# A change to a kernel

A Trainium2 kernel in raw Bass. Each change is traced through the code before it is run; then its result is given, and at the end why.

## The inputs

From the reference program:

~~~python
kernel_name = 'mk_dlrm_tower_d1_rec_r8_f508f8'
~~~

The reference program's inputs, by name, type and shape:

~~~text
r_dense_features: float32 [512, 128]
ids: int32 [512, 26]
tbl_0: float32 [12500, 128]
tbl_1: float32 [1000, 128]
tbl_2: float32 [12500, 128]
tbl_3: float32 [125000, 128]
tbl_4: float32 [12500, 128]
tbl_5: float32 [12500, 128]
tbl_6: float32 [12500, 128]
tbl_7: float32 [1000, 128]
tbl_8: float32 [12500, 128]
tbl_9: float32 [1250, 128]
tbl_10: float32 [1000, 128]
tbl_11: float32 [12500, 128]
tbl_12: float32 [12500, 128]
tbl_13: float32 [1000, 128]
tbl_14: float32 [1000, 128]
tbl_15: float32 [1000, 128]
tbl_16: float32 [1250, 128]
tbl_17: float32 [1000, 128]
tbl_18: float32 [1250, 128]
tbl_19: float32 [12500, 128]
tbl_20: float32 [1000, 128]
tbl_21: float32 [1000, 128]
tbl_22: float32 [1250, 128]
tbl_23: float32 [1000, 128]
tbl_24: float32 [1000, 128]
tbl_25: float32 [1000, 128]
W_top1: float32 [607, 512]
b_top1: float32 [512]
W_top2: float32 [512, 256]
b_top2: float32 [256]
W_top3: float32 [256, 1]
~~~

## The kernel

This version passes the check below.

~~~python
import concourse.bass as bass
from concourse import mybir
from contextlib import ExitStack
P = 128
BATCH = 512
TILES = BATCH // P
DIM = 128
TABLES = 26
FEATURES = TABLES + 1
H1, H2 = 512, 256
ROWS = [12500, 1000, 12500, 125000, 12500, 12500, 12500, 1000, 12500, 1250, 1000, 12500, 12500,
        1000, 1000, 1000, 1250, 1000, 1250, 12500, 1000, 1000, 1250, 1000, 1000, 1000]
ONEHOT = [15, 20, 21, 22, 23, 24, 25]
OH_PARTS = 125
KEPT_RUNS = [(16, 1, 0), (21, 6, 1)]
MAX_CHUNKS = 10
PIECE = MAX_CHUNKS // 2
RAW_SLOTS = 3
PIECE_SLOTS = 2
PAIR_LOADS_PER_PIECE = 4
OH_SLOTS = 4
GROUPS = [[17, 18, 19, 20], [12, 13, 14, 15], [8, 9, 10, 11], [4, 5, 6, 7], [0, 1, 2, 3]]
GPT = len(GROUPS)
GATHER_SLOTS = 3
SPG = 4
QUAD = 32
MOVING = FEATURES + 1
QUARTERS = 4
QG = P // SPG // QUARTERS
QCOLS = P // QUARTERS
GSTRIDE = 128
KT = (FEATURES + 3) // 4
ET_SLOTS = TILES - 1
NK = [min(KT, FEATURES - KT * q) for q in range(4)]
BIAS_ROW = 3 * QUAD + FEATURES
DENSE2 = DIM + FEATURES * TABLES // 2
def chunks(i):
    return ROWS[ONEHOT[i]] // OH_PARTS
def pair_row(g):
    return DIM + g * TABLES - g * (g - 1) // 2
def build(nc, dense, ids, tables, w1, b1, w2, b2, w3, out):
    fp32, f32r, i32 = mybir.dt.float32, mybir.dt.float32r, mybir.dt.int32
    ALU, ACT = mybir.AluOpType, mybir.ActivationFunctionType
    NOH = len(ONEHOT)
    PIECES = 2 * NOH
    NGROUPS = GPT * TILES
    first_chunk = [sum(chunks(j) for j in range(i)) for i in range(NOH + 1)]
    ctx = ExitStack()
    with ctx:
        def sb(name, shape, dt=fp32):
            return ctx.enter_context(nc.sbuf_tensor(name, shape, dt))
        def ps(name, shape, dt=fp32):
            return ctx.enter_context(nc.psum_tensor(name, shape, dt))
        def sem(name):
            return ctx.enter_context(nc.semaphore(name))
        ident = sb("ident", [P, P])
        ids_i = sb("ids_i", [P, TILES, TABLES], i32)
        ids_f = sb("ids_f", [P, TILES, TABLES])
        ids_bc = sb("ids_bc", [P, 2, BATCH], mybir.dt.float16)
        rowid = {c: sb(f"rowid{c}", [P, c]) for c in sorted({chunks(i) for i in range(NOH)})}
        dense_sb = sb("dense_sb", [P, TILES, DIM])
        gathered = sb("gathered", [P, GATHER_SLOTS, 4, DIM])
        et_hi = sb("et_hi", [P, ET_SLOTS, P * QUAD], f32r)
        et_lo = sb("et_lo", [P, ET_SLOTS, P * MOVING], f32r)
        keep_hi = sb("keep_hi", [P, NOH, P], f32r)
        keep_lo = sb("keep_lo", [P, NOH, P], f32r)
        tab_raw = sb("tab_raw", [P, RAW_SLOTS, PIECE * DIM])
        tab_hi = sb("tab_hi", [P, PIECE_SLOTS, PIECE * DIM], f32r)
        tab_lo = sb("tab_lo", [P, PIECE_SLOTS, PIECE * DIM], f32r)
        onehot = sb("onehot", [P, OH_SLOTS, BATCH], f32r)
        dense_hi = sb("dense_hi", [P, 2, P], f32r)
        dense_lo = sb("dense_lo", [P, 2, P], f32r)
        w_raw = sb("w_raw", [P, KT, H1])
        w_mask = sb("w_mask", [P, KT])
        w1_hi = sb("w1_hi", [P, KT + 1, H1], f32r)
        w1_lo = sb("w1_lo", [P, KT + 1, H1], f32r)
        w2_hi = sb("w2_hi", [P, H1 // P, H2], f32r)
        w2_lo = sb("w2_lo", [P, H1 // P, H2], f32r)
        w3_bc = sb("w3_bc", [P, H2])
        g_raw = sb("g_raw", [P, 2, KT, QCOLS])
        g_hi = sb("g_hi", [P, KT, P], f32r)
        g_lo = sb("g_lo", [P, KT, P], f32r)
        h1_sb = sb("h1_sb", [P, H1])
        h1t_hi = sb("h1t_hi", [P, H1 // P, P], f32r)
        h1t_lo = sb("h1t_lo", [P, H1 // P, P], f32r)
        y = sb("y", [P, TILES])
        gram_ps = ps("gram_ps", [P, 4 * 512])
        trans_ps = ps("trans_ps", [P, 2, 512])
        mlp_ps = ps("mlp_ps", [P, H1])
        misc_ps = ps("misc_ps", [P, 512])
        ids_in = sem("ids_in")
        dense_in = sem("dense_in")
        tab_in = [sem(f"tab_in{s}") for s in range(RAW_SLOTS)]
        above_in = sem("above_in")
        below_in = sem("below_in")
        w1_dense_in = sem("w1_dense_in")
        w2_in = sem("w2_in")
        small_in = sem("small_in")
        gather_in = [sem(f"gather_in{s}") for s in range(GATHER_SLOTS)]
        ident_zero = sem("ident_zero")
        pool_consts = sem("pool_consts")
        dve_consts = sem("dve_consts")
        ids_f_ready = sem("ids_f_ready")
        ids_ps_ready = sem("ids_ps_ready")
        ids_bc_ready = sem("ids_bc_ready")
        tab_hi_ready = sem("tab_hi_ready")
        tab_lo_ready = sem("tab_lo_ready")
        onehot_ready = sem("onehot_ready")
        chunk_done = sem("chunk_done")
        oh_done = sem("oh_done")
        oh_copied = sem("oh_copied")
        kept_hi_back = sem("kept_hi_back")
        kept_lo_back = sem("kept_lo_back")
        w_sum_ready = sem("w_sum_ready")
        w_hi_ready = sem("w_hi_ready")
        w_lo_ready = sem("w_lo_ready")
        trans_ready = sem("trans_ready")
        trans_hi_done = sem("trans_hi_done")
        trans_lo_done = sem("trans_lo_done")
        gram_ready = sem("gram_ready")
        moved_act = sem("moved_act")
        moved_dve = sem("moved_dve")
        g_hi_ready = sem("g_hi_ready")
        g_lo_ready = sem("g_lo_ready")
        h1_ready = sem("h1_ready")
        h1_relu = sem("h1_relu")
        h1t_ready = sem("h1t_ready")
        h1t_hi_ready = sem("h1t_hi_ready")
        h1t_lo_ready = sem("h1t_lo_ready")
        h2_ready = sem("h2_ready")
        y_ready = sem("y_ready")
        y_out = sem("y_out")
        def f32(ap):
            return ap.bitcast(fp32)
        def et_cols(et, t, f0, n):
            return et[:, t % ET_SLOTS, :].rearrange("p (n f) -> p f n", n=P)[:, f0:f0 + n, :]
        def et_feature(et, f):
            return et[:, :, :].rearrange("p t (n f) -> p t n f", n=P)[:, :, :, f]
        def et_stationary(t, j):
            return et_hi[:, t % ET_SLOTS, j * P:(j + 1) * P]
        def gram_block(s, q, nk, u):
            v = gram_ps[QUAD * s:QUAD * s + FEATURES, (u % 2) * QG * GSTRIDE:(u % 2 + 1) * QG * GSTRIDE]
            v = v.rearrange("p (j c) -> p c j", c=GSTRIDE)
            c0 = s * MOVING + KT * q
            return v[:, c0:c0 + nk, :]
        def g_block(s, q, nk, u):
            v = g_raw[QUAD * q:QUAD * q + FEATURES, u % 2, 0:nk, :].rearrange("p k (j s) -> p k s j", s=SPG)
            return v[:, :, s, :]
        def quarter(g, u):
            return g[:, :, u * QCOLS:(u + 1) * QCOLS]
        w1_dense_a = h1_sb[:, :]
        w1_dense_b = tab_raw[:, RAW_SLOTS - 1, 0:H1]
        b2_row = tab_raw[0:1, 0, 0:H2]
        ones_row = tab_raw[0:1, 1, 0:P]
        above_loads, below_loads = [], []
        for f in range(FEATURES - 1):
            q, k = divmod(f + 1, KT)
            r = pair_row(f) - k
            above_loads.append((w_raw[QUAD * q + f::QUAD, :, :],
                                w1[r:r + (4 - q) * KT, :].rearrange("(a k) n -> a k n", k=KT)))
        for g in range(FEATURES - 1):
            q, k = divmod(g, KT)
            below_loads.append((w_raw[QUAD * q + g + 1:QUAD * q + FEATURES, k, :],
                                w1[pair_row(g):pair_row(g) + FEATURES - 1 - g, :]))
        below_loads.append((w_raw[BIAS_ROW:BIAS_ROW + 1, KT - 1, :], b1.rearrange("(a n) -> a n", a=1)))
        STAGES = ["dense"] + list(range(KT)) + ["w2"]
        w2_raw = w_raw[:, 0:2, :].rearrange("p a n -> p (a n)").rearrange("p (c n) -> p c n", n=H2)
        block = ctx.enter_context(nc.Block())
        @block.sync
        def _(sp):
            sp.dma_start(ids_i[:, :, :], ids.rearrange("(p t) s -> p t s", t=TILES)).then_inc(ids_in, 16)
            def load_piece(n):
                i, h = n // 2, n % 2
                c = chunks(i) // 2
                if n >= RAW_SLOTS:
                    sp.wait_ge(tab_lo_ready, n - RAW_SLOTS + 1)
                src = tables[ONEHOT[i]].rearrange("(p c) d -> p (c d)", p=OH_PARTS)
                src = src[:, h * c * DIM:(h + 1) * c * DIM]
                sp.dma_start(tab_raw[0:OH_PARTS, n % RAW_SLOTS, 0:c * DIM], src).then_inc(tab_in[n % RAW_SLOTS], 16)
            load_piece(0)
            sp.dma_start(w1_dense_a, w1[0:DIM, :]).then_inc(w1_dense_in, 16)
            sp.dma_start(w1_dense_b, w1[DENSE2:DENSE2 + DIM, :]).then_inc(w1_dense_in, 16)
            load_piece(1)
            sp.dma_start(dense_sb[:, :, :], dense.rearrange("(p t) d -> p t d", t=TILES)).then_inc(dense_in, 16)
            sp.dma_start(w3_bc[:, :], w3.rearrange("a b -> (a b)").partition_broadcast(P)).then_inc(small_in, 16)
            sp.wait_ge(w_sum_ready, 1)
            load_piece(2)
            sp.wait_ge(dve_consts, 1)
            def load_pairs(a, b):
                for n in range(a, min(b, len(above_loads) + len(below_loads))):
                    if n < len(above_loads):
                        sp.dma_start(*above_loads[n]).then_inc(above_in, 16)
                    else:
                        if n == len(above_loads):
                            sp.wait_ge(above_in, 16 * n)
                        sp.dma_start(*below_loads[n - len(above_loads)]).then_inc(below_in, 16)
            for n in range(RAW_SLOTS, PIECES):
                a = (n - RAW_SLOTS) * PAIR_LOADS_PER_PIECE
                load_pairs(a, a + PAIR_LOADS_PER_PIECE)
                load_piece(n)
            load_pairs(a + PAIR_LOADS_PER_PIECE, len(above_loads) + len(below_loads))
            sp.wait_ge(tab_lo_ready, PIECES)
            sp.dma_start(b2_row, b2.rearrange("(a n) -> a n", a=1)).then_inc(small_in, 16)
            sp.wait_ge(w_lo_ready, STAGES.index(1) + 1)
            sp.dma_start(w2_raw, w2.rearrange("(c p) n -> p c n", p=P)).then_inc(w2_in, 16)
            sp.wait_ge(y_ready, TILES)
            sp.dma_start(out.rearrange("(p t) a -> p (t a)", t=TILES), y[:, :]).then_inc(y_out, 16)
            sp.wait_ge(y_out, 16)
        @block.gpsimd
        def _(pool):
            pool.memset(ident[:, :], 0.0).then_inc(ident_zero, 1)
            pool.memset(g_raw[:, :, KT - 1, :], 0.0).then_inc(ident_zero, 1)
            for c, r in rowid.items():
                pool.iota(r[:, :], pattern=[[1, c]], base=0, channel_multiplier=c,
                          allow_small_or_imprecise_dtypes=True).then_inc(pool_consts, 1)
            pool.memset(w_mask[:, :], 2.0).then_inc(ident_zero, 1)
            pool.wait_ge(ident_zero, 3)
            pool.affine_select(out=ident[:, :], in_=ident[:, :], compare_op=ALU.not_equal, fill=1.0, base=0,
                               pattern=[[-1, P]], channel_multiplier=1).then_inc(pool_consts, 1)
            pool.affine_select(out=g_raw[:, :, KT - 1, :], in_=g_raw[:, :, KT - 1, :], compare_op=ALU.not_equal,
                               fill=0.5, base=-BIAS_ROW, pattern=[[0, 2], [0, QCOLS]], channel_multiplier=1)\
                .then_inc(pool_consts, 1)
            for q in range(4):
                m = w_mask[:, 0:NK[q]]
                if q > 0:
                    pool.wait_ge(pool_consts, len(rowid) + 2 + q)
                pool.affine_select(out=m, in_=m, compare_op=ALU.not_equal, fill=0.0, base=-(QUAD + KT) * q,
                                   pattern=[[-1, NK[q]]], channel_multiplier=1).then_inc(pool_consts, 1)
            pool.wait_ge(ids_in, 16)
            for n in range(NGROUPS):
                t, fs = n // GPT, GROUPS[n % GPT]
                if n >= GATHER_SLOTS:
                    pool.wait_ge(trans_ready, n - GATHER_SLOTS + 1)
                for f in fs:
                    if f > 0:
                        pool.indirect_dma_start(
                            out=gathered[:, n % GATHER_SLOTS, f - fs[0], :], out_offset=None, in_=tables[f - 1],
                            in_offset=bass.IndirectOffsetOnAxis(ap=ids_i[:, t, f - 1:f], axis=0),
                        ).then_inc(gather_in[n % GATHER_SLOTS], 16)
        CONSTS = len(rowid) + 2 + 4
        gather_need, gather_count = [], [0] * GATHER_SLOTS
        for n in range(NGROUPS):
            gather_count[n % GATHER_SLOTS] += 16 * sum(f > 0 for f in GROUPS[n % GPT])
            gather_need.append(gather_count[n % GATHER_SLOTS])
        order = [("weights", "dense")]
        order += [("ids", 0), ("split", 0), ("onehots", 0)]
        n, clock = 0, 9.0
        for piece in range(PIECES):
            if piece % 2 == 0 and piece // 2 + 1 < NOH:
                order.append(("ids", piece // 2 + 1))
            order.append(("piece", piece))
            if piece + 1 < PIECES:
                order += [("split", piece + 1), ("onehots", piece + 1)]
            if piece % 2 == 1:
                order.append(("copy", piece // 2))
            clock += 2.2
            if clock > 4 + 4.2 * (n + 1):
                order.append(("group", n))
                n, clock = n + 1, clock + 0.6
            if piece >= 2 * NOH - 2:
                a = 4 * (piece - 2 * NOH + 2)
                order += [("weights", k) for k in range(a, min(a + 4, KT))]
        def groups(upto):
            nonlocal n
            order.extend(("group", m) for m in range(n, upto))
            n = max(n, upto)
        def grams(t, *us):
            for u in us:
                order.append(("gram", t, u))
                if u > 0:
                    order.append(("gram_split", t, u - 1))
            if us[-1] == QUARTERS - 1:
                order.append(("gram_split", t, u))
        groups(8)
        grams(0, 0, 1)
        groups(9)
        grams(0, 2, 3)
        order += [("weights", "w2"), ("kept",)]
        groups(10)
        order += [("mlp1", 0)]
        grams(1, 0)
        order += [("h1t", 0)]
        grams(1, 1, 2, 3)
        groups(12)
        order += [("mlp2", 0), ("mlp1", 1), ("group", 12), ("h1t", 1), ("group", 13), ("mlp2", 1), ("group", 14)]
        n = 15
        grams(2, 0, 1, 2, 3)
        groups(16)
        order += [("mlp1", 2)]
        groups(17)
        order += [("h1t", 2)]
        groups(18)
        order += [("mlp2", 2)]
        groups(20)
        grams(3, 0, 1, 2, 3)
        order += [("mlp1", 3), ("h1t", 3), ("mlp2", 3)]
        @block.tensor
        def _(pe):
            def broadcast_ids(i):
                if i == 0:
                    pe.wait_ge(ids_f_ready, 1)
                    pe.wait_ge(pool_consts, CONSTS)
                else:
                    pe.wait_ge(ids_bc_ready, i)
                for t in range(TILES):
                    s = ONEHOT[i]
                    last = nc.tensor.transpose(misc_ps[:, t * P:(t + 1) * P],
                                               ids_f[:, t, s:s + 1].broadcast_to([P, P]), ident[:, :])
                last.then_inc(ids_ps_ready, 1)
            def piece(n):
                i, h = n // 2, n % 2
                C = chunks(i)
                bank = (i % 2) * 1024
                if h == 0 and i >= 2:
                    pe.wait_ge(oh_copied, i - 1)
                pe.wait_ge(tab_lo_ready, n + 1)
                for c in range(h * C // 2, (h + 1) * C // 2):
                    x = first_chunk[i] + c
                    pe.wait_ge(onehot_ready, x + 1)
                    cc = c - h * C // 2
                    for part, src in enumerate((tab_hi, tab_lo)):
                        last = nc.tensor.matmul(gram_ps[:, bank + part * 512:bank + (part + 1) * 512],
                                                src[0:OH_PARTS, n % PIECE_SLOTS, cc * DIM:(cc + 1) * DIM],
                                                onehot[0:OH_PARTS, x % OH_SLOTS, :],
                                                start=(c == 0), stop=(c == C - 1))
                    last.then_inc(chunk_done, 1)
            def group(n):
                t, fs = n // GPT, GROUPS[n % GPT]
                if n == 0:
                    pe.wait_ge(dense_in, 16)
                if n >= 2:
                    pe.wait_ge(trans_lo_done, n - 1)
                pe.wait_ge(gather_in[n % GATHER_SLOTS], gather_need[n])
                for a, f in enumerate(fs):
                    src = gathered[:, n % GATHER_SLOTS, a, :] if f > 0 else dense_sb[:, t, :]
                    last = nc.tensor.transpose(trans_ps[:, n % 2, a * P:(a + 1) * P], src, ident[:, :])
                last.then_inc(trans_ready, 1)
            def gram(t, u):
                if (t, u) == (0, 0):
                    pe.wait_ge(oh_copied, NOH)
                    pe.wait_ge(dve_consts, 2)
                elif QUARTERS * t + u >= 2:
                    pe.wait_ge(moved_act, QUARTERS * t + u - 1)
                    pe.wait_ge(moved_dve, QUARTERS * t + u - 1)
                if u == 0:
                    pe.wait_ge(trans_lo_done, GPT * (t + 1))
                if t == TILES - 1 and u == 0:
                    pe.wait_ge(kept_hi_back, 1)
                    pe.wait_ge(kept_lo_back, 1)
                for jj in range(QG):
                    j = u * QG + jj
                    a = (u % 2) * QG * GSTRIDE + jj * GSTRIDE
                    dst = gram_ps[:, a:a + SPG * MOVING]
                    his = et_stationary(t, j).rearrange("p (s f) -> p s f", f=QUAD)[:, :, 0:MOVING]
                    los = et_lo[:, t % ET_SLOTS, j * SPG * MOVING:(j + 1) * SPG * MOVING]
                    nc.tensor.matmul(dst.rearrange("p (s f) -> p s f", f=MOVING), et_stationary(t, j), his,
                                     start=True, stop=False)
                    last = nc.tensor.matmul(dst, et_stationary(t, j), los, start=False, stop=True)
                last.then_inc(gram_ready, 1)
            def mlp1(t):
                if t == 0:
                    pe.wait_ge(w_lo_ready, KT + 1)
                else:
                    pe.wait_ge(h1_relu, t)
                parts = [(dense_hi[:, t % 2, :], dense_lo[:, t % 2, :], KT)]
                parts += [(g_hi[:, k, :], g_lo[:, k, :], k) for k in range(KT)]
                for n, (hi, lo, k) in enumerate(parts):
                    if n == 1:
                        pe.wait_ge(g_lo_ready, QUARTERS * (t + 1))
                    nc.tensor.matmul(mlp_ps[:, :], hi, w1_hi[:, k, :], start=(n == 0), stop=False)
                    nc.tensor.matmul(mlp_ps[:, :], hi, w1_lo[:, k, :], start=False, stop=False)
                    last = nc.tensor.matmul(mlp_ps[:, :], lo, w1_hi[:, k, :], start=False, stop=(n == KT))
                last.then_inc(h1_ready, 1)
            def h1t(t):
                if t == 0:
                    pe.wait_ge(ids_bc_ready, NOH)
                else:
                    pe.wait_ge(y_ready, t)
                pe.wait_ge(h1_relu, t + 1)
                for c in range(H1 // P):
                    last = nc.tensor.transpose(misc_ps[:, c * P:(c + 1) * P], h1_sb[:, c * P:(c + 1) * P], ident[:, :])
                last.then_inc(h1t_ready, 1)
            def mlp2(t):
                if t == 0:
                    pe.wait_ge(small_in, 32)
                    pe.wait_ge(dve_consts, 4)
                    pe.wait_ge(w_lo_ready, len(STAGES))
                h2_ps = misc_ps[:, 0:H2]
                pe.wait_ge(h1t_lo_ready, t + 1)
                nc.tensor.matmul(h2_ps, ones_row, b2_row, start=True, stop=False)
                for c in range(H1 // P):
                    nc.tensor.matmul(h2_ps, h1t_hi[:, c, :], w2_hi[:, c, :], start=False, stop=False)
                    nc.tensor.matmul(h2_ps, h1t_hi[:, c, :], w2_lo[:, c, :], start=False, stop=False)
                    last = nc.tensor.matmul(h2_ps, h1t_lo[:, c, :], w2_hi[:, c, :], start=False,
                                            stop=(c == H1 // P - 1))
                last.then_inc(h2_ready, 1)
            steps = {"ids": broadcast_ids, "piece": piece, "group": group, "gram": gram, "mlp1": mlp1,
                     "h1t": h1t, "mlp2": mlp2}
            for kind, *at in order:
                if kind in steps:
                    steps[kind](*at)
        @block.scalar
        def _(act):
            def broadcast_ids(i):
                act.wait_ge(ids_ps_ready, i + 1)
                if i >= 2:
                    act.wait_ge(onehot_ready, first_chunk[i - 1])
                nc.scalar.activation(ids_bc[:, i % 2, :], misc_ps[:, :], ACT.Copy).then_inc(ids_bc_ready, 1)
            def split_piece(n):
                c = chunks(n // 2) // 2
                act.wait_ge(tab_in[n % RAW_SLOTS], 16 * (n // RAW_SLOTS + 1))
                if n >= PIECE_SLOTS:
                    m = n - PIECE_SLOTS
                    act.wait_ge(chunk_done, first_chunk[m // 2] + (m % 2 + 1) * chunks(m // 2) // 2)
                nc.scalar.activation(tab_hi[0:OH_PARTS, n % PIECE_SLOTS, 0:c * DIM],
                                     tab_raw[0:OH_PARTS, n % RAW_SLOTS, 0:c * DIM], ACT.Copy)\
                  .then_inc(tab_hi_ready, 1)
            def copy_onehot(i):
                f = ONEHOT[i] + 1
                act.wait_ge(chunk_done, first_chunk[i + 1])
                for n, (et, keep, scale) in enumerate(((et_hi, keep_hi, 0.5), (et_lo, keep_lo, 1.0))):
                    bank = gram_ps[:, (i % 2) * 1024 + n * 512:(i % 2) * 1024 + (n + 1) * 512]
                    nc.scalar.activation(et_feature(et, f),
                                         bank[:, 0:ET_SLOTS * P].rearrange("p (t n) -> p t n", n=P), ACT.Copy,
                                         scale=scale)
                    last = nc.scalar.activation(keep[:, i, :], bank[:, ET_SLOTS * P:], ACT.Copy, scale=scale)
                last.then_inc(oh_copied, 1)
            def group(n):
                t, fs = n // GPT, GROUPS[n % GPT]
                act.wait_ge(trans_ready, n + 1)
                if t == TILES - 1 and n % GPT == 0:
                    act.wait_ge(gram_ready, QUARTERS)
                if fs[0] == 0:
                    if t >= 2:
                        act.wait_ge(h1_ready, t - 1)
                    nc.scalar.activation(dense_hi[:, t % 2, :], trans_ps[:, n % 2, 0:P], ACT.Copy)
                nc.scalar.activation(et_cols(et_hi, t, fs[0], len(fs)),
                                     trans_ps[:, n % 2, 0:len(fs) * P].rearrange("p (f n) -> p f n", n=P), ACT.Copy,
                                     scale=0.5).then_inc(trans_hi_done, 1)
            def weights(w):
                if w == "dense":
                    act.wait_ge(w_sum_ready, 1)
                    src, dst, scale = w1_dense_a, w1_hi[:, KT, :], 1.0
                elif w == "w2":
                    act.wait_ge(w2_in, 16)
                    src, dst, scale = w2_raw, w2_hi[:, :, :], 1.0
                else:
                    act.wait_ge(pool_consts, CONSTS)
                    act.wait_ge(below_in, 16 * len(below_loads))
                    src, dst, scale = w_raw[:, w, :], w1_hi[:, w, :], w_mask[:, w:w + 1]
                nc.scalar.activation(dst, src, ACT.Copy, scale=scale).then_inc(w_hi_ready, 1)
            def gram(t, u):
                x = QUARTERS * t + u
                act.wait_ge(gram_ready, x + 1)
                if x == 0:
                    act.wait_ge(dve_consts, 3)
                elif x >= 2:
                    act.wait_ge(g_lo_ready, x - 1)
                for s in (0, 1):
                    for q in range(4):
                        last = nc.scalar.activation(g_block(s, q, NK[q], u), gram_block(s, q, NK[q], u), ACT.Copy)
                last.then_inc(moved_act, 1)
            def gram_split(t, u):
                x = QUARTERS * t + u
                if x == 0:
                    act.wait_ge(pool_consts, CONSTS)
                if u == 0 and t > 0:
                    act.wait_ge(h1_ready, t)
                act.wait_ge(moved_act, x + 1)
                act.wait_ge(moved_dve, x + 1)
                nc.scalar.activation(quarter(g_hi, u), g_raw[:, u % 2, :, :], ACT.Copy).then_inc(g_hi_ready, 1)
            def mlp1(t):
                if t == 0:
                    act.wait_ge(w_lo_ready, 1)
                else:
                    act.wait_ge(h1t_ready, t)
                act.wait_ge(h1_ready, t + 1)
                nc.scalar.activation(h1_sb[:, :], mlp_ps[:, :], ACT.Relu).then_inc(h1_relu, 1)
            def h1t(t):
                act.wait_ge(h1t_ready, t + 1)
                if t > 0:
                    act.wait_ge(h2_ready, t)
                nc.scalar.activation(h1t_hi[:, :, :], misc_ps[:, :].rearrange("p (c n) -> p c n", n=P), ACT.Copy)\
                  .then_inc(h1t_hi_ready, 1)
            def kept():
                act.wait_ge(gram_ready, QUARTERS)
                for f0, n, i0 in KEPT_RUNS:
                    last = nc.scalar.activation(et_cols(et_hi, TILES - 1, f0, n), f32(keep_hi[:, i0:i0 + n, :]),
                                                ACT.Copy)
                last.then_inc(kept_hi_back, 1)
            steps = {"ids": broadcast_ids, "split": split_piece, "copy": copy_onehot, "group": group,
                     "weights": weights, "gram": gram, "gram_split": gram_split, "mlp1": mlp1, "h1t": h1t,
                     "kept": kept}
            for kind, *at in order:
                if kind in steps:
                    steps[kind](*at)
        @block.vector
        def _(dve):
            def split_piece(n):
                c = chunks(n // 2) // 2
                dve.wait_ge(tab_hi_ready, n + 1)
                nc.vector.tensor_tensor(tab_lo[0:OH_PARTS, n % PIECE_SLOTS, 0:c * DIM],
                                        tab_raw[0:OH_PARTS, n % RAW_SLOTS, 0:c * DIM],
                                        f32(tab_hi[0:OH_PARTS, n % PIECE_SLOTS, 0:c * DIM]), ALU.subtract)\
                  .then_inc(tab_lo_ready, 1)
            def onehots(n):
                i, h = n // 2, n % 2
                if h == 0:
                    dve.wait_ge(ids_bc_ready, i + 1)
                C = chunks(i)
                for c in range(h * C // 2, (h + 1) * C // 2):
                    x = first_chunk[i] + c
                    if x >= OH_SLOTS:
                        dve.wait_ge(chunk_done, x - OH_SLOTS + 1)
                    nc.vector.tensor_scalar(onehot[0:OH_PARTS, x % OH_SLOTS, :], ids_bc[0:OH_PARTS, i % 2, :],
                                            rowid[C][0:OH_PARTS, c:c + 1], None, ALU.is_equal)\
                      .then_inc(onehot_ready, 1)
            def group(n):
                t, fs = n // GPT, GROUPS[n % GPT]
                dve.wait_ge(trans_hi_done, n + 1)
                if t == TILES - 1 and n % GPT == 0:
                    dve.wait_ge(gram_ready, QUARTERS)
                if fs[0] == 0:
                    if t >= 2:
                        dve.wait_ge(h1_ready, t - 1)
                    nc.vector.tensor_tensor(dense_lo[:, t % 2, :], trans_ps[:, n % 2, 0:P],
                                            f32(dense_hi[:, t % 2, :]), ALU.subtract)
                nc.vector.scalar_tensor_tensor(
                    out=et_cols(et_lo, t, fs[0], len(fs)), in0=f32(et_cols(et_hi, t, fs[0], len(fs))), scalar=-2.0,
                    in1=trans_ps[:, n % 2, 0:len(fs) * P].rearrange("p (f n) -> p f n", n=P),
                    op0=ALU.mult, op1=ALU.add).then_inc(trans_lo_done, 1)
            def weights(w):
                if w == "dense":
                    dve.wait_ge(w1_dense_in, 32)
                    nc.vector.tensor_tensor(w1_dense_a, w1_dense_a, w1_dense_b, ALU.add).then_inc(w_sum_ready, 1)
                    src, hi, lo, scale = w1_dense_a, w1_hi[:, KT, :], w1_lo[:, KT, :], 1.0
                elif w == "w2":
                    src, hi, lo, scale = w2_raw, w2_hi[:, :, :], w2_lo[:, :, :], 1.0
                else:
                    src, hi, lo, scale = w_raw[:, w, :], w1_hi[:, w, :], w1_lo[:, w, :], w_mask[:, w:w + 1]
                dve.wait_ge(w_hi_ready, STAGES.index(w) + 1)
                nc.vector.scalar_tensor_tensor(out=lo, in0=src, scalar=scale, in1=f32(hi), op0=ALU.mult,
                                               op1=ALU.subtract).then_inc(w_lo_ready, 1)
            def gram(t, u):
                x = QUARTERS * t + u
                dve.wait_ge(gram_ready, x + 1)
                if x >= 2:
                    dve.wait_ge(g_lo_ready, x - 1)
                for s in (2, 3):
                    for q in range(4):
                        last = nc.vector.tensor_copy(g_block(s, q, NK[q], u), gram_block(s, q, NK[q], u))
                last.then_inc(moved_dve, 1)
            def gram_split(t, u):
                x = QUARTERS * t + u
                if u == 0 and t > 0:
                    dve.wait_ge(h1_ready, t)
                dve.wait_ge(moved_dve, x + 1)
                dve.wait_ge(g_hi_ready, x + 1)
                nc.vector.tensor_tensor(quarter(g_lo, u), g_raw[:, u % 2, :, :], f32(quarter(g_hi, u)), ALU.subtract)\
                  .then_inc(g_lo_ready, 1)
            def h1t(t):
                dve.wait_ge(h1t_hi_ready, t + 1)
                nc.vector.tensor_tensor(h1t_lo[:, :, :], misc_ps[:, :].rearrange("p (c n) -> p c n", n=P),
                                        f32(h1t_hi[:, :, :]), ALU.subtract).then_inc(h1t_lo_ready, 1)
            def mlp2(t):
                dve.wait_ge(h2_ready, t + 1)
                nc.vector.scalar_tensor_tensor(out=misc_ps[:, H2:2 * H2], in0=misc_ps[:, 0:H2], scalar=0.0,
                                               in1=w3_bc[:, :], op0=ALU.max, op1=ALU.mult, accum_out=y[:, t:t + 1])\
                  .then_inc(y_ready, 1)
            nc.vector.memset(w_raw[:, :, :], 0.0).then_inc(dve_consts, 1)
            dve.wait_ge(ids_in, 16)
            nc.vector.tensor_copy(ids_f[:, :, :], ids_i[:, :, :]).then_inc(ids_f_ready, 1)
            for et, f in ((et_hi, QUAD), (et_lo, MOVING)):
                last = nc.vector.memset(f32(et[:, :, :]).rearrange("p t (n f) -> p (t n) f", f=f)[:, :, FEATURES:], 0.0)
            last.then_inc(dve_consts, 1)
            nc.vector.memset(g_raw[:, :, 0:KT - 1, :], 0.0).then_inc(dve_consts, 1)
            def kept():
                dve.wait_ge(gram_ready, QUARTERS)
                dve.wait_ge(oh_copied, NOH)
                for f0, n, i0 in KEPT_RUNS:
                    last = nc.vector.tensor_copy(et_cols(et_lo, TILES - 1, f0, n), f32(keep_lo[:, i0:i0 + n, :]))
                last.then_inc(kept_lo_back, 1)
                nc.vector.memset(ones_row, 1.0).then_inc(dve_consts, 1)
            steps = {"split": split_piece, "onehots": onehots, "group": group, "weights": weights, "gram": gram,
                     "gram_split": gram_split, "h1t": h1t, "mlp2": mlp2, "kept": kept}
            dve.wait_ge(pool_consts, CONSTS)
            for kind, *at in order:
                if kind in steps:
                    steps[kind](*at)
def kernel(**inputs):
    import numpy as _np
    import concourse.bacc as _bacc
    from concourse import mybir as _mybir
    from concourse.bass_utils import run_bass_kernel_spmd as _run
    nc = _bacc.Bacc("TRN2", target_bir_lowering=False, num_devices=1)
    arrays, aps = {}, {}
    for name, value in inputs.items():
        a = _np.ascontiguousarray(value)
        arrays[f"in_{name}"] = a
        aps[name] = nc.dram_tensor(f"in_{name}", a.shape, _mybir.dt.from_np(a.dtype), kind="ExternalInput").ap()
    out = nc.dram_tensor("out_y", (BATCH, 1), _mybir.dt.float32, kind="ExternalOutput").ap()
    build(nc, aps["r_dense_features"], aps["ids"], [aps[f"tbl_{s}"] for s in range(TABLES)],
          aps["W_top1"], aps["b_top1"], aps["W_top2"], aps["b_top2"], aps["W_top3"], out)
    return _run(nc, [arrays], core_ids=[0]).results[0]["out_y"]
~~~

## The check

Each version is built for the chip and then run in the instruction-level simulator with its race detector on. The run must end, and the outputs must be finite and agree with the reference within bounds. A version can fail by a data race, a semaphore race, a deadlock, NaN or inf, wrong values, a read of memory that it has not written, or a refusal by the build. The simulator fills memory that was never written with NaN and refuses most reads of bytes that still belong to an earlier tile. The race detector takes semaphore waits and drains, with what follows from them, as order. Queue order serves between TensorE's matmuls and transposes, except in the row-tile case below; on another engine it does not order a compute instruction's write after an earlier compute instruction's read, whatever the distance. It also counts as data races, when nothing orders them, two engines on one PSUM bank and 32-partition quadrant, reads included; two matmuls from different row tiles of one tiling mode into one bank and quadrant; and two Pool instructions in which different Q7 cores both read or both write the same 16 partitions, the cores being counted from each operand's start partition. A wait on an engine's compute instruction covers its earlier compute instructions. Most reads of SBUF or PSUM bytes last written under another tensor's name are refused, padding included.

## Change 1, to the kernel above

~~~diff
--- before.py
+++ after.py
@@ -21,7 +21,7 @@
 OH_SLOTS = 4
 GROUPS = [[17, 18, 19, 20], [12, 13, 14, 15], [8, 9, 10, 11], [4, 5, 6, 7], [0, 1, 2, 3]]
 GPT = len(GROUPS)
-GATHER_SLOTS = 3
+GATHER_SLOTS = 4
 SPG = 4
 QUAD = 32
 MOVING = FEATURES + 1
@@ -98,6 +98,7 @@
         small_in = sem("small_in")
         gather_in = [sem(f"gather_in{s}") for s in range(GATHER_SLOTS)]
         ident_zero = sem("ident_zero")
+        w_raw_zero = sem("w_raw_zero")
         pool_consts = sem("pool_consts")
         dve_consts = sem("dve_consts")
         ids_f_ready = sem("ids_f_ready")
@@ -166,6 +167,16 @@
         STAGES = ["dense"] + list(range(KT)) + ["w2"]
         w2_raw = w_raw[:, 0:2, :].rearrange("p a n -> p (a n)").rearrange("p (c n) -> p c n", n=H2)
         block = ctx.enter_context(nc.Block())
+        slot_of, had_before, gather_need, users, counts = [], [], [], [None] * GATHER_SLOTS, [0] * GATHER_SLOTS
+        for n in range(NGROUPS):
+            rows = sum(f > 0 for f in GROUPS[n % GPT])
+            slot = sum(u > 0 for u in gather_need) % GATHER_SLOTS
+            slot_of.append(slot)
+            had_before.append(users[slot])
+            counts[slot] += 16 * rows
+            gather_need.append(counts[slot] if rows else 0)
+            if rows:
+                users[slot] = n
         @block.sync
         def _(sp):
             sp.dma_start(ids_i[:, :, :], ids.rearrange("(p t) s -> p t s", t=TILES)).then_inc(ids_in, 16)
@@ -185,7 +196,7 @@
             sp.dma_start(w3_bc[:, :], w3.rearrange("a b -> (a b)").partition_broadcast(P)).then_inc(small_in, 16)
             sp.wait_ge(w_sum_ready, 1)
             load_piece(2)
-            sp.wait_ge(dve_consts, 1)
+            sp.wait_ge(w_raw_zero, 1)
             def load_pairs(a, b):
                 for n in range(a, min(b, len(above_loads) + len(below_loads))):
                     if n < len(above_loads):
@@ -229,19 +240,15 @@
             pool.wait_ge(ids_in, 16)
             for n in range(NGROUPS):
                 t, fs = n // GPT, GROUPS[n % GPT]
-                if n >= GATHER_SLOTS:
-                    pool.wait_ge(trans_ready, n - GATHER_SLOTS + 1)
+                if had_before[n] is not None and gather_need[n] > 0:
+                    pool.wait_ge(trans_ready, had_before[n] + 1)
                 for f in fs:
                     if f > 0:
                         pool.indirect_dma_start(
-                            out=gathered[:, n % GATHER_SLOTS, f - fs[0], :], out_offset=None, in_=tables[f - 1],
+                            out=gathered[:, slot_of[n], f - fs[0], :], out_offset=None, in_=tables[f - 1],
                             in_offset=bass.IndirectOffsetOnAxis(ap=ids_i[:, t, f - 1:f], axis=0),
-                        ).then_inc(gather_in[n % GATHER_SLOTS], 16)
+                        ).then_inc(gather_in[slot_of[n]], 16)
         CONSTS = len(rowid) + 2 + 4
-        gather_need, gather_count = [], [0] * GATHER_SLOTS
-        for n in range(NGROUPS):
-            gather_count[n % GATHER_SLOTS] += 16 * sum(f > 0 for f in GROUPS[n % GPT])
-            gather_need.append(gather_count[n % GATHER_SLOTS])
         order = [("weights", "dense")]
         order += [("ids", 0), ("split", 0), ("onehots", 0)]
         n, clock = 0, 9.0
@@ -271,29 +278,14 @@
                     order.append(("gram_split", t, u - 1))
             if us[-1] == QUARTERS - 1:
                 order.append(("gram_split", t, u))
-        groups(8)
-        grams(0, 0, 1)
-        groups(9)
-        grams(0, 2, 3)
-        order += [("weights", "w2"), ("kept",)]
-        groups(10)
-        order += [("mlp1", 0)]
-        grams(1, 0)
-        order += [("h1t", 0)]
-        grams(1, 1, 2, 3)
-        groups(12)
-        order += [("mlp2", 0), ("mlp1", 1), ("group", 12), ("h1t", 1), ("group", 13), ("mlp2", 1), ("group", 14)]
-        n = 15
-        grams(2, 0, 1, 2, 3)
-        groups(16)
-        order += [("mlp1", 2)]
-        groups(17)
-        order += [("h1t", 2)]
-        groups(18)
-        order += [("mlp2", 2)]
-        groups(20)
-        grams(3, 0, 1, 2, 3)
-        order += [("mlp1", 3), ("h1t", 3), ("mlp2", 3)]
+        order += [("zeros",)]
+        groups(GPT)
+        grams(0, 0, 1, 2, 3)
+        order += [("kept",), ("mlp1", 0), ("h1t", 0), ("weights", "w2"), ("mlp2", 0)]
+        for t in range(1, TILES):
+            groups(GPT * (t + 1))
+            grams(t, 0, 1, 2, 3)
+            order += [("mlp1", t), ("h1t", t), ("mlp2", t)]
         @block.tensor
         def _(pe):
             def broadcast_ids(i):
@@ -330,15 +322,16 @@
                     pe.wait_ge(dense_in, 16)
                 if n >= 2:
                     pe.wait_ge(trans_lo_done, n - 1)
-                pe.wait_ge(gather_in[n % GATHER_SLOTS], gather_need[n])
+                if gather_need[n] > 0:
+                    pe.wait_ge(gather_in[slot_of[n]], gather_need[n])
                 for a, f in enumerate(fs):
-                    src = gathered[:, n % GATHER_SLOTS, a, :] if f > 0 else dense_sb[:, t, :]
+                    src = gathered[:, slot_of[n], a, :] if f > 0 else dense_sb[:, t, :]
                     last = nc.tensor.transpose(trans_ps[:, n % 2, a * P:(a + 1) * P], src, ident[:, :])
                 last.then_inc(trans_ready, 1)
             def gram(t, u):
                 if (t, u) == (0, 0):
                     pe.wait_ge(oh_copied, NOH)
-                    pe.wait_ge(dve_consts, 2)
+                    pe.wait_ge(dve_consts, 1)
                 elif QUARTERS * t + u >= 2:
                     pe.wait_ge(moved_act, QUARTERS * t + u - 1)
                     pe.wait_ge(moved_dve, QUARTERS * t + u - 1)
@@ -383,7 +376,7 @@
             def mlp2(t):
                 if t == 0:
                     pe.wait_ge(small_in, 32)
-                    pe.wait_ge(dve_consts, 4)
+                    pe.wait_ge(dve_consts, 3)
                     pe.wait_ge(w_lo_ready, len(STAGES))
                 h2_ps = misc_ps[:, 0:H2]
                 pe.wait_ge(h1t_lo_ready, t + 1)
@@ -453,7 +446,7 @@
                 x = QUARTERS * t + u
                 act.wait_ge(gram_ready, x + 1)
                 if x == 0:
-                    act.wait_ge(dve_consts, 3)
+                    act.wait_ge(dve_consts, 2)
                 elif x >= 2:
                     act.wait_ge(g_lo_ready, x - 1)
                 for s in (0, 1):
@@ -491,6 +484,10 @@
             steps = {"ids": broadcast_ids, "split": split_piece, "copy": copy_onehot, "group": group,
                      "weights": weights, "gram": gram, "gram_split": gram_split, "mlp1": mlp1, "h1t": h1t,
                      "kept": kept}
+            act.wait_ge(pool_consts, 1)
+            zero_times = next(iter(rowid.values()))[:, 0:1].broadcast_to([P, KT * H1])
+            nc.scalar.activation(w_raw[:, :, :].rearrange("p k n -> p (k n)"), zero_times, ACT.Copy, scale=0.0)\
+              .then_inc(w_raw_zero, 1)
             for kind, *at in order:
                 if kind in steps:
                     steps[kind](*at)
@@ -544,7 +541,9 @@
             def gram(t, u):
                 x = QUARTERS * t + u
                 dve.wait_ge(gram_ready, x + 1)
-                if x >= 2:
+                if x == 0:
+                    dve.wait_ge(dve_consts, 2)
+                elif x >= 2:
                     dve.wait_ge(g_lo_ready, x - 1)
                 for s in (2, 3):
                     for q in range(4):
@@ -567,13 +566,12 @@
                 nc.vector.scalar_tensor_tensor(out=misc_ps[:, H2:2 * H2], in0=misc_ps[:, 0:H2], scalar=0.0,
                                                in1=w3_bc[:, :], op0=ALU.max, op1=ALU.mult, accum_out=y[:, t:t + 1])\
                   .then_inc(y_ready, 1)
-            nc.vector.memset(w_raw[:, :, :], 0.0).then_inc(dve_consts, 1)
-            dve.wait_ge(ids_in, 16)
-            nc.vector.tensor_copy(ids_f[:, :, :], ids_i[:, :, :]).then_inc(ids_f_ready, 1)
-            for et, f in ((et_hi, QUAD), (et_lo, MOVING)):
-                last = nc.vector.memset(f32(et[:, :, :]).rearrange("p t (n f) -> p (t n) f", f=f)[:, :, FEATURES:], 0.0)
-            last.then_inc(dve_consts, 1)
-            nc.vector.memset(g_raw[:, :, 0:KT - 1, :], 0.0).then_inc(dve_consts, 1)
+            def zeros():
+                for et, f in ((et_hi, QUAD), (et_lo, MOVING)):
+                    last = nc.vector.memset(f32(et[:, :, :]).rearrange("p t (n f) -> p (t n) f", f=f)[:, :, FEATURES:],
+                                            0.0)
+                last.then_inc(dve_consts, 1)
+                nc.vector.memset(g_raw[:, :, 0:KT - 1, :], 0.0).then_inc(dve_consts, 1)
             def kept():
                 dve.wait_ge(gram_ready, QUARTERS)
                 dve.wait_ge(oh_copied, NOH)
@@ -582,7 +580,9 @@
                 last.then_inc(kept_lo_back, 1)
                 nc.vector.memset(ones_row, 1.0).then_inc(dve_consts, 1)
             steps = {"split": split_piece, "onehots": onehots, "group": group, "weights": weights, "gram": gram,
-                     "gram_split": gram_split, "h1t": h1t, "mlp2": mlp2, "kept": kept}
+                     "gram_split": gram_split, "h1t": h1t, "mlp2": mlp2, "kept": kept, "zeros": zeros}
+            dve.wait_ge(ids_in, 16)
+            nc.vector.tensor_copy(ids_f[:, :, :], ids_i[:, :, :]).then_inc(ids_f_ready, 1)
             dve.wait_ge(pool_consts, CONSTS)
             for kind, *at in order:
                 if kind in steps:
~~~

### Trace

1. The diff in order.
- `GATHER_SLOTS` goes from 3 to 4: `gathered` and the `gather_in` list grow.
- New semaphore `w_raw_zero`.
- Slot tables `slot_of`, `had_before`, `gather_need` are built before the engine blocks; Pool and PE index with them.
- SP waits on `w_raw_zero` in place of `dve_consts` 1.
- The tail of `order` is rewritten: `zeros`, then tiles one after another; `w2` and `kept` move.
- `dve_consts` thresholds drop by one (PE 1 and 3, ACT 2), and DVE `gram` gains a wait for 2.
- ACT zeroes `w_raw` from a broadcast `rowid` column.
- The DVE memsets of `et_hi`, `et_lo` and `g_raw` become `zeros()`; the `ids_f` copy goes first.

2. Space, in bytes per partition. ident 512, ids_i and ids_f 832, ids_bc 2048, rowid 32+40, dense_sb 2048: 5512. gathered is 4*4*128*4 = 8192: 13704. et_hi 49152, et_lo 43008: 105864. keeps 7168: 113032. tab_raw 7680, tab_hi and tab_lo 10240: 130952. onehot 8192, dense_hi/lo 2048: 141192. w_raw 14336, w_mask 28: 155556. w1 pair 32768, w2 pair 8192: 196516. w3_bc 1024, g_raw 1792, g pair 7168: 206500. h1_sb 2048, h1t pair 4096, y 16: 212660. The Trainium skill's SBUF page leaves about 208 KiB = 212992 after the descriptor scratch. The rest is 332. Rounding each to 32 bytes adds 44, leaving 288. It fits, narrowly. A further builder reservation is not printed.

3. Slot tables. Every group has rows > 0: four in most, three in `[0, 1, 2, 3]`. So `sum(u > 0 ...) % 4` gives n % 4. n=0..3: `had_before` None. n=4: slot 0, wait `trans_ready` 1. n=10: slot 2, previous user 6, wait 7. n=19: slot 3, previous 15, wait 16. Needs in slot 0: 64 (n=0), then 64+48=112 (n=4), then 176 (n=8). PE waits for the same number on the same slot. Can a later group's DMA fill the count early? Group n+4 is issued only after `trans_ready` n+1, which follows PE's wait and its reads; closed for both the count and the overwrite. The loop leaves n=19 in `build`, but `n, clock = 0, 9.0` resets it before `groups` uses it.

4. New ACT write. `zero_times` is column 0 of `rowid8` (chunk sizes sort to 8, 10), stretched with step 0 to [P, 3584]; the output is [P, 7*512 = 3584]. Both are fp32 in SBUF and ScalarE may read and write there. Who writes the source? The first iota, which makes the first increment of `pool_consts`; ACT waits for 1. The values are 8p, finite, so 8p * 0.0 = 0 and no NaN arises. Can something else satisfy that 1? The memsets and `w_mask` increment `ident_zero`; the other `pool_consts` increments come later from the same engine. The value 1 therefore identifies the first iota.

5. Readers and writers of `w_raw`. SP issues pair loads after `w_raw_zero` 1. Below loads start after `above_in` 16*26. ACT `weights(k)` waits for all `below_in`, DVE waits for `w_hi_ready`; both follow the zeroing through the DMAs. The w2 load waits for `w_lo_ready` 3 (dense, 0, 1), so planes 0 and 1 have been read. No gap.

6. Does the late `et` memset collide with ACT's feature copies? Formerly the memsets preceded the first one-hot, so `copy_onehot` was ordered after them; that order is gone. `zeros` writes columns 27..31 of each 32 in `et_hi` and 27 of each 28 in `et_lo`. Copies and groups write 0..26 only. Bytes are disjoint. The kernel already has unordered, interleaved disjoint writes into `g_raw`, ACT for s=0,1 and DVE for s=2,3. PE is the only reader of the padding, and `gram(0,0)` waits for `dve_consts` 1, the increment after both memsets.

7. `dve_consts` counts: et memsets 1, g_raw memset 2, `ones_row` 3, all DVE. ACT's first `gram` waits for 2 before writing planes 0..5. DVE does too, and `zeros` stands earlier in its own queue, so the self-wait ends. Plane 6 comes from Pool: DVE waited CONSTS at the start, ACT waited CONSTS in `weights(0)`. `mlp2` waits for 3, raised in `kept`, which now precedes it. `ones_row` overwrites tab_raw slot 1, whose last piece is 13; `oh_copied` 7 covers its readers.

8. Run of `order`. The clock gives groups 0..8 inside the pieces (after pieces 0,1,2,4,6,7,9,11,12), so n=9. `groups(5)` adds nothing and n stays 9. Then gram0, gram1, split0, gram2, split1, gram3, split2, split3, kept, mlp1 0, h1t 0, w2, mlp2 0, group 9, four grams of tile 1, and so on; groups 10..14 precede tile 2, 15..19 tile 3. No group is lost or repeated.

9. Does any wait point forward? `mlp1(0)` needs `w_lo_ready` 8: dense plus seven, all before. w2 needs `w2_in`; SP gets there after `tab_lo_ready` 14 and `w_lo_ready` 3, both earlier. `mlp2(0)` needs `w_lo_ready` 9, and w2 is just before it on ACT and DVE. `small_in` 32 needs the b2 load, issued before the w2 load. Group 15 needs `gram_ready` 4. Group 14 needs `h1_ready` 1 and group 19 needs 2. `gram(3,0)` needs both kept semaphores. Every one lies behind in the common order.

10. Buffer reuse in the new order. `gram` x=4 waits for moved 3, which frees banks 0 and 1; its ACT and DVE sides wait for `g_lo_ready` 3, hence split 2. `gram_split(1,0)` waits for `h1_ready` 1 before overwriting `g_hi` and `g_lo`. `dense_hi[t%2]` at t=2 waits for mlp1 0. h1_sb: relu t waits for `h1t_ready` t; for t=0 it waits for `w_lo_ready` 1, the last reader of `w1_dense_a`.

11. PSUM. Is misc_ps touched by two engines at once, with h1t and mlp2 adjacent? PE h1t, then ACT (`h1t_ready`), then DVE (`h1t_hi_ready`), then PE mlp2 (`h1t_lo_ready`), then DVE (`h2_ready`), then the next PE h1t (`y_ready`). It is a chain. For trans_ps, PE waits for `trans_lo_done` n-1 before reusing bank n%2, and gram halves alternate between bank pairs 0-1 and 2-3. ACT and DVE read different quadrants of the gram banks.

12. Early DVE: `ids_in` 16 precedes the copy to `ids_f`, and PE waits for `ids_f_ready`. SP, Pool and ACT need nothing of the removed memsets.

13. Weighing: no missing order, changed count or cycle was found. The riskiest new access is ACT's zeroing of `w_raw`, closed by `act.wait_ge(pool_consts, 1)` before it and `sp.wait_ge(w_raw_zero, 1)` after it. The remaining doubt is the margin of about 288 bytes and the late padding memsets beside ACT's copies. The forecast is a pass.

Verdict before the run: it passes the check (chance of passing: 85 in 100).

### Result

The version passed the check.

## Why change 1 passed

A near version failed with a data race:

~~~text
RaceCondition: Single-core race (core 0)
WRITE(g_raw) without proper synchronization with prior op WRITE(g_raw) which is DVE instruction #95, but this WRITE is only synchronized with DVE instructions through #94.
Prior Instruction I-1838 : DVE Memset out=[dt.float32@g_raw_set:[[448, 128], [224, 2], [1, 192]]] mode=Const constant=0  update:S[dve_consts]++1
Current Instruction I-1840 : DVE TensorCopy wait:S[gram_ready]>=1 out=[dt.float32@g_raw_set+2:[[448, 27], [4, 56]]] in=[dt.float32@gram_ps_set+131128:[[2048, 27], [1, 7], [128, 8]]] 
~~~

From that version to this one:

~~~diff
--- before.py
+++ after.py
@@ -542,5 +542,7 @@
                 x = QUARTERS * t + u
                 dve.wait_ge(gram_ready, x + 1)
-                if x >= 2:
+                if x == 0:
+                    dve.wait_ge(dve_consts, 2)
+                elif x >= 2:
                     dve.wait_ge(g_lo_ready, x - 1)
                 for s in (2, 3):
~~~

The most delicate place is the `g_raw` memset, now in `zeros()` and followed on DVE by the first `gram`. `("zeros",)` comes after all pieces. `groups(GPT)` adds nothing, since n is already 9, so `gram(0, 0)` follows directly. PE waits there for `dve_consts` 1, raised by the second `et` memset. `gram_ready` 1 therefore carries DVE's progress only up to that memset, and the `g_raw` memset is one instruction later.

The new `dve.wait_ge(dve_consts, 2)` orders it before `tensor_copy` writes into the same planes.

The near version lacks only that branch. Its message names the pair: I-1838, the Memset that raises `dve_consts` (#95), against I-1840, a TensorCopy waiting only for `gram_ready` 1 and "only synchronized with DVE instructions through #94". The deciding rule, from the message, is that DVE queue order does not order two DVE writes here.

The kernel before the change needed no such wait. Its memset stood before every piece, and PE waited for later DVE increments (`tab_lo_ready`, `onehot_ready`) before raising `gram_ready`. The check says that a wait on an engine's compute instruction covers its earlier compute instructions. Whether trn2 would corrupt this write pair is not run.

The trace in hindsight. Step 7 decided it: "ACT's first `gram` waits for 2 before writing planes 0..5. DVE does too". It never adds that `gram_ready` stops one memset short, and step 13 ranks ACT's zeroing of `w_raw` as riskiest instead. Step 12 is false: "SP, Pool and ACT need nothing of the removed memsets". SP's pair loads need the zeroed `w_raw` (`w_raw_zero` 1), and ACT's `gram` needs the moved `g_raw` memset (`dve_consts` 2). The sums in step 2 (212660, 288 left), the counts in step 3 and the nine groups in step 8 recount correctly. The pass settles, for this check, the space doubt and the padding memsets beside ACT's copies.

To carry over. When an initialising memset moves next to the first overwrite on the same VectorE queue, check which increment the overwrite's wait really carries. An indirect wait through another engine covers only the instructions up to the one which that engine waited for.
